# A change to a kernel

A Trainium2 kernel in raw Bass. Each change is traced through the code before it is run; then its result is given, and at the end why.

## The inputs

The reference program's inputs, by name, type and shape:

~~~text
L0_attn_x: float32 [8, 512, 128]
L0_attn_qkv_w: float32 [384, 128]
L0_attn_out_w: float32 [128, 128]
L0_attn_hex_w: float32 [6, 128]
L0_attn_hamming_lambda_logit: float32 []
L0_attn_q6_w: float32 [6, 128]
L0_attn_transforms: float32 [7, 6, 6]
L0_attn_transform_weights: float32 [16, 7]
L0_attn_scale_logit: float32 []
L0_attn_sips_alpha: float32 [1]
L0_attn_sips_beta: float32 [1]
L0_ffn_W_r: float32 [128, 128]
L0_ffn_W_k: float32 [128, 128]
L0_ffn_W_v: float32 [128, 128]
L0_ffn_mu_r: float32 [128]
L0_ffn_mu_k: float32 [128]
~~~

## The kernel

This version passes the check below. Parts that the changes do not touch are left out, as marked.

~~~python
from contextlib import ExitStack
import concourse.bass as bass
from concourse import mybir
from concourse.alu_op_type import AluOpType as ALU
ACT = mybir.ActivationFunctionType
AX = mybir.AxisListType
F32 = mybir.dt.float32
BF16 = mybir.dt.bfloat16
DVE0_ONES = 1
DVE0_BETA = 7
DVE0_WEIGHTS = 11
DVE0_TWMAX = 13
DVE0_TW = 19
DVE0_TWT = 20
DVE0_LATTICE = 21
DVE0_ABS = 22
DVE0_SHIFT = 31
DVE0_END = 38
P = 128
LEVELS = 3
LN_EPS = 1e-5
TEMP = 0.5
QUADS = 4
PAIRS_PER_QUAD = 5
PAIRS = QUADS * PAIRS_PER_QUAD
LAST_OF_GROUP = [1, 1, 3, 3, 4]
PAIR_BUFFERS = 10
PSUM_PAIRS = 3
BIAS_LAG = 1
EXP_LAG = 2
VALUES_LAG = 6
Q, K, J, G = range(4)
PREP_UNITS = {0: ["xT"], 2: ["q"], 3: ["k"], 4: ["F"], 7: ["G"], 9: ["v"]}
POST_UNITS = {1: ["oT0"], 6: ["oT1"], 8: ["aT"], 10: ["y"], 14: ["x1T"], 16: ["kk"], 17: ["rr"], 18: ["kv"]}
ACT_UNITS = {"xT", "q", "k", "F", "kk", "rr"}
def period_uses(post, prep):
    uses = []
    for t in range(PAIRS):
        uses += PREP_UNITS.get(t, []) if prep else []
        uses += POST_UNITS.get(t, []) if post else []
    return uses
class Side:
    def __init__(self, batches):
        self.last = batches - 1
        self.prologue = self.first = period_uses(False, True)
        self.steady = period_uses(True, True)
        self.end = self.epilogue = period_uses(True, False)
    def uses(self, b):
        if not isinstance(b, int):
            return self.steady
        return {-1: self.prologue, 0: self.first, self.last: self.end,
                self.last + 1: self.epilogue}.get(b, self.steady)
    @staticmethod
    def of(uses, act):
        return sum((u in ACT_UNITS) == act for u in uses)
    def start(self, b, act):
        if isinstance(b, int) and b < 1:
            return 0 if b < 0 else self.of(self.prologue, act)
        if isinstance(b, int) and b > self.last:
            return self.start(self.last, act) + self.of(self.end, act)
        return (b - 1) * self.of(self.steady, act) + self.of(self.prologue + self.first, act)
    def through(self, b, use):
        act = use in ACT_UNITS
        uses = self.uses(b)
        return self.start(b, act) + self.of(uses[:uses.index(use) + 1], act)
    def before(self, b, use):
        n = self.uses(b).index(use)
        if n:
            last = self.uses(b)[n - 1]
            return last in ACT_UNITS, self.through(b, last)
        if isinstance(b, int) and b < 0:
            return None
        last = (self.uses(b - 1) if isinstance(b, int) else self.steady)[-1]
        assert last not in ACT_UNITS
        return False, self.start(b, False)
def build(nc, x, qkv_w, out_w, hex_w, lam_logit, q6_w, transforms, transform_weights, scale_logit,
          alpha, beta, w_r, w_k, w_v, mu_r, mu_k, out):
    B, T, D = x.shape
    H, NT = transform_weights.shape
    NB = hex_w.shape[0]
    HD = D // H
    JB = T // P
    assert D == P and H == 4 * QUADS and JB == 4 and B % 2 == 0
    QK_ROWS = LEVELS * LEVELS * HD
    LAT_ROWS = LEVELS * LEVELS * NB
    SHIFT_ROW = 2 * LAT_ROWS
    BIAS_ROWS = SHIFT_ROW + LEVELS
    HEX_J, HEX_I = 32, 96
    NP = HD * 2
    side_units = Side(B)
    with ExitStack() as ctx:
        def sb(name, shape, dt=F32):
            return ctx.enter_context(nc.sbuf_tensor(name, shape, dt))
        def sem(name):
            return ctx.enter_context(nc.semaphore(name))
        raw = ctx.enter_context(nc.psum_tensor("raw", [P, PSUM_PAIRS, 1024], F32))
        side_bank = ctx.enter_context(nc.psum_tensor("side_bank", [P, 512], F32))
        sums = ctx.enter_context(nc.psum_tensor("sums", [P, 512], F32))
        ident = sb("ident", [P, P])
# ... lines 100 to 102 left out
        woT = sb("woT", [P, P])
        w_r_mix = [sb(f"w_r_mix{n}", [P, P]) for n in range(2)]
        w_k_mix = [sb(f"w_k_mix{n}", [P, P]) for n in range(2)]
        w_vT = sb("w_vT", [P, P])
# ... lines 107 to 124 left out
        minus_half = sb("minus_half", [P, JB])
# ... lines 126 to 142 left out
        x_res = sb("x_res", [P, JB, D])
        sums_sb = sb("sums_sb", [P, 2, T])
        den_inv = sb("den_inv", [P, 2, JB, H // 2])
        attnT = sb("attnT", [P, T])
        res = sb("res", [P, JB, D])
        bn = sb("bn", [P, JB, 6])
        mean_var = sb("mean_var", [P, JB, 2])
        var_eps = sb("var_eps", [P, JB])
        rstd = sb("rstd", [P, JB])
        x1 = sb("x1", [P, JB, D])
        attn = x1
        x1T = sb("x1T", [P, 1 + T])
        gated = sb("gated", [P, JB, D])
        k_act = sb("k_act", [P, T])
        r_tanh = sb("r_tanh", [P, JB, D])
        final = sb("final", [P, JB, D])
        scratch = nc.dram_tensor("scratch", [3, LEVELS, P, T], BF16, kind="Internal").ap()
        lattice_i = nc.dram_tensor("lattice_i", [LEVELS, NB * H, T], BF16, kind="Internal").ap()
        hamming_i = nc.dram_tensor("hamming_i", [LEVELS, NB, T], BF16, kind="Internal").ap()
        ones_dram = nc.dram_tensor("ones_dram", [H, LEVELS * T], BF16, kind="Internal").ap()
# ... lines 163 to 175 left out
        scores_done = sem("scores_done")
        exp_done = sem("exp_done")
        mask_done = sem("mask_done")
        pv_done = sem("pv_done")
        sums_read = sem("sums_read")
        dve_unit = sem("dve_unit")
        act_unit = sem("act_unit")
        dve_freed = sem("dve_freed")
        act_freed = sem("act_freed")
        x_in = sem("x_in")
        j_ready = sem("j_ready")
        hi_done, mid_done = sem("hi_done"), sem("mid_done")
        rest_done, lo_done = sem("rest_done"), sem("lo_done")
        SCR_DMAS = [1, 1, 1, 2]
        scr_in = [sem(f"scratch_in{n}") for n in range(4)]
        STACK_DMAS = [1, LEVELS, 2, 1 + LEVELS]
        stack_in = [sem(f"stack_in{n}") for n in range(4)]
        first_qk, first_g, second_in = sem("first_qk_in"), sem("first_g_in"), sem("second_in")
        xres_in = sem("xres_in")
        den_done, attn_done = sem("den_done"), sem("attn_done")
        res_done = sem("res_done")
        bn_done, aggr_done = sem("bn_done"), sem("aggr_done")
        eps_done, rstd_done = sem("eps_done"), sem("rstd_done")
        centred = sem("centred")
        norm_done = sem("norm_done")
        kact_done = sem("kact_done")
        gate_done = sem("gate_done")
        stored = sem("stored")
        passed = sem("passed")
        block = ctx.enter_context(nc.Block())
        def side_place(b, use):
            if isinstance(b, int) and b < 0 and use in ("q", "k"):
                u = "qk".index(use)
                return raw[:, 2, 512 * u:512 * (u + 1)]
            return side_bank[:]
        def pair_units(t):
            quad, p = divmod(t, PAIRS_PER_QUAD)
            if p < 2:
                return [[(4 * quad + r, 0, 0, T)] for r in (2 * p, 2 * p + 1)]
            if p < 4:
                return [[(4 * quad + r, 1, 0, 3 * P), (4 * quad + r, 3, 3 * P, P)] for r in (2 * p - 4, 2 * p - 3)]
            return [[(4 * quad + r, 2, (r % 2) * 2 * P, 2 * P) for r in (2 * u, 2 * u + 1)] for u in range(2)]
        def last_of_group(t):
            quad, p = divmod(t, PAIRS_PER_QUAD)
            return quad * PAIRS_PER_QUAD + LAST_OF_GROUP[p]
        def pair_probs(t):
            return probs[:, t % PAIR_BUFFERS]
        def lagged(b, t, lag):
            return (b, t - lag) if t >= lag else (b - 1, t - lag + PAIRS)
        def stand_alone(eng):
            eng.sem_inc(passed, 1)
        @block.sync
        def _(sp):
# ... lines 229 to 231 left out
            for at, w in ((0, q6_w), (HEX_J, hex_w)):
                sp.dma_start(w_nat[at:at + LEVELS * NB, 7, :],
                             w.unsqueeze(0).broadcast_to([LEVELS, NB, D])).then_inc(s_wf, 16)
            sp.dma_start(w_nat[HEX_I:HEX_I + NB, 7, :], hex_w).then_inc(s_wf, 16)
            sp.dma_start(scal[:, 3:4], beta.partition_broadcast(P)).then_inc(s_beta, 16)
# ... lines 237 to 250 left out
            def to_dram(kind):
                done = scr_in[kind]
                if kind == G:
                    sp.dma_start(lattice_i.rearrange("l p i -> p l i"), parts[0:NB * H, G]).then_inc(done, 16)
                    sp.dma_start(hamming_i.rearrange("l p i -> p l i"),
                                 parts[HEX_I:HEX_I + NB, G]).then_inc(done, 16)
                else:
                    sp.dma_start(scratch[kind].rearrange("l p i -> p l i"), parts[:, kind]).then_inc(done, 16)
            def load_stack(kind, par, ready, heads=(0, H)):
                first, n = heads[0] * T, (heads[1] - heads[0]) * T
                if kind == Q:
                    src = scratch[Q].rearrange("l (d h) i -> (l d) (h i)", h=H)[:, first:first + n]
                    sp.dma_start(q_stack[par][:, first:first + n],
                                 src.unsqueeze(0).broadcast_to([LEVELS, LEVELS * HD, n])).then_inc(ready, 16)
                for level in range(LEVELS):
                    r, ham = level * LEVELS * HD, LAT_ROWS + level * LEVELS * NB
                    if kind == K:
                        src = scratch[K, level].rearrange("(d h) i -> d (h i)", h=H)[:, first:first + n]
                        sp.dma_start(k_stack[par][r:r + LEVELS * HD, first:first + n],
                                     src.unsqueeze(0).broadcast_to([LEVELS, HD, n])).then_inc(ready, 16)
                    if kind == G:
                        src = hamming_i.rearrange("l e i -> (l e) i").unsqueeze(1)
                        sp.dma_start(i_stack[par][ham:ham + LEVELS * NB, first:first + n].rearrange(
                                         "e (h i) -> e h i", i=T),
                                     src.broadcast_to([LEVELS * NB, n // T, T])).then_inc(ready, 16)
                if kind == J:
                    for at, row in ((0, 0), (LAT_ROWS, HEX_J)):
                        sp.dma_start(j_stack[par][at:at + LAT_ROWS, :],
                                     scratch[J][:, row:row + LEVELS * NB, :]).then_inc(ready, 16)
                if kind == G:
                    src = lattice_i.rearrange("l (e h) i -> (l e) (h i)", h=H)[:, first:first + n]
                    sp.dma_start(i_stack[par][0:LAT_ROWS, first:first + n],
                                 src.unsqueeze(0).broadcast_to([LEVELS, LEVELS * NB, n])).then_inc(ready, 16)
            def stacks(n, par):
                for kind in (Q, K, J, G):
                    sp.wait_ge(lo_done, 4 * n + kind + 1)
                    stand_alone(sp)
                    sp.wait_ge(stack_in[kind], 16 * STACK_DMAS[kind] * n)
                    to_dram(kind)
                if not (isinstance(n, int) and n < 2):
                    sp.wait_ge(raw_ready, PAIRS * (n - 1))
                    stand_alone(sp)
                    sp.wait_ge(bias_ready, PAIRS * (n - 1))
                for kind in (Q, K, J, G):
                    sp.wait_ge(scr_in[kind], 16 * SCR_DMAS[kind] * (n + 1))
                    load_stack(kind, par, stack_in[kind])
# ... lines 297 to 306 left out
                sp.wait_ge(scr_in[J], 16)
                load_stack(J, 0, stack_in[J])
                sp.wait_ge(scr_in[G], 16 * SCR_DMAS[G])
                load_stack(G, 0, first_g, (0, 4))
                sp.wait_ge(s_consts, 1)
                for n in range(2):
                    sp.dma_start(j_stack[n][SHIFT_ROW:BIAS_ROWS, :], shift_row).then_inc(s_const_rows, 16)
                for kind in (Q, K, G):
                    load_stack(kind, 0, second_in, (4, 8))
                for kind in (Q, K, G):
                    load_stack(kind, 0, stack_in[kind], (8, H))
            def period(b, par, post, prep):
                if post:
                    sp.wait_ge(dve_freed, side_units.start(b, False))
                    stand_alone(sp)
                    sp.dma_start(x_res[:], x[b - 1].rearrange("(n p) c -> p n c", p=P)).then_inc(xres_in, 16)
                if prep:
                    stacks(b + 1, 1 - par)
                if post:
                    store(b - 1)
            def store(n):
                sp.wait_ge(norm_done, 2 * (n + 1))
                stand_alone(sp)
                sp.dma_start(out[n].rearrange("(n p) c -> p n c", p=P), final[:]).then_inc(stored, 16)
                sp.wait_ge(stored, 16 * (n + 1))
                stand_alone(sp)
            first_stacks()
            period(0, 0, False, True)
            with sp.Fori(1, B - 2, 2) as i:
                period(i, 1, True, True)
                period(i + 1, 0, True, True)
            period(B - 1, 1, True, False)
            sp.wait_ge(dve_freed, side_units.start(B - 1, False) + side_units.of(side_units.end, False))
            sp.dma_start(x_res[:], x[B - 1].rearrange("(n p) c -> p n c", p=P)).then_inc(xres_in, 16)
            store(B - 1)
        @block.tensor
        def _(pe):
            def mm(o, lhsT, rhs, start=True, stop=True, **kw):
                return nc.tensor.matmul(o, lhsT, rhs, start=start, stop=stop, **kw)
            def scores(b, par, t):
                first = isinstance(b, int) and b == 0
                if first and t == 0:
                    pe.wait_ge(first_qk, 16 * (1 + LEVELS))
                elif first and t == PAIRS_PER_QUAD:
                    pe.wait_ge(second_in, 16 * (1 + LEVELS + 1 + LEVELS))
                elif t == (2 * PAIRS_PER_QUAD if first else 0):
                    pe.wait_ge(stack_in[Q], 16 * STACK_DMAS[Q] * (b + 1))
                    pe.wait_ge(stack_in[K], 16 * STACK_DMAS[K] * (b + 1))
                if first and t < PSUM_PAIRS:
                    pe.wait_ge(s_dve0, DVE0_END if t else DVE0_WEIGHTS)
                else:
                    before = t - PSUM_PAIRS if t >= PSUM_PAIRS else \
                        max(o for o in range(PAIRS) if o % PSUM_PAIRS == t) - PAIRS
                    pe.wait_ge(scores_done, PAIRS * b + before + 1)
                for u, bank in enumerate(pair_units(t)):
                    for h, jb, at, n in bank:
# ... lines 363 to 366 left out
            def biases(b, par, t):
                first = isinstance(b, int) and b == 0
                if t == 0:
                    pe.wait_ge(stack_in[J], 16 * STACK_DMAS[J] * (b + 1))
                if first and t == 0:
                    pe.wait_ge(first_g, 16 * (1 + LEVELS))
                    pe.wait_ge(s_const_rows, 16 * 4)
                elif t == (2 * PAIRS_PER_QUAD if first else 0):
                    pe.wait_ge(stack_in[G], 16 * STACK_DMAS[G] * (b + 1))
                pe.wait_ge(tanh_done, PAIRS * b + t + 1)
                for u, bank in enumerate(pair_units(t)):
                    for h, jb, at, n in bank:
                        last = mm(raw[:, t % PSUM_PAIRS, 512 * u + at:512 * u + at + n],
                                  j_stack[par][:, jb * P:(jb + 1) * P],
                                  i_stack[par][:, h * T + jb * P:(h + 1) * T])
                last.then_inc(bias_ready, 1)
            def weighted(b, par, t):
                quad, p = divmod(t, PAIRS_PER_QUAD)
                k, s = divmod(quad, 2)
                pe.wait_ge(mask_done, PAIRS * b + last_of_group(t) + 1)
                if t == 0:
                    pe.wait_ge(mid_done, 4 * (b + 1))
                if t == PAIRS // 2 or (t == 0 and not (isinstance(b, int) and b == 0)):
                    pe.wait_ge(sums_read, 2 * b + k)
                first_pair = last_of_group(t) - (1 if p < 4 else 0)
                def head(r, a, z):
                    return pair_probs(first_pair + (r // 2 if p < 4 else 0))[:, r % 2 if p < 4 else r // 2, a:z]
                jb, first, cols_of = [
                    (0, 0, lambda r: head(r, 0, T // 2)), (0, T // 2, lambda r: head(r, T // 2, T)),
                    (1, P, lambda r: head(r, 0, 3 * P)), (3, 3 * P, lambda r: head(r, 3 * P, T)),
                    (2, 2 * P, lambda r: head(r, (r % 2) * 2 * P, (r % 2 + 1) * 2 * P))][p]
                for r in range(4):
                    rhs = cols_of(r)
                    last = mm(sums[32 * r:32 * r + 32, first:first + rhs.shape[-1]],
                              values[par][:, jb, 4 * quad + r, :], rhs, start=(s == 0 and p == 0),
                              stop=(s == 1 and p == PAIRS_PER_QUAD - 1), skip_group_check=True)
                last.then_inc(pv_done, 1)
            def four(o, lhsT, rhs):
                for n in range(JB):
                    last = mm(o[:, n * P:(n + 1) * P], lhsT[:, n * P:(n + 1) * P], rhs)
                return last
            def four_transposes(o, src):
                for n in range(JB):
                    last = nc.tensor.transpose(o[:, n * P:(n + 1) * P], src(n), ident[:])
                return last
            def side(b, use):
                nx, pv = b + 1, b - 1
                o = side_place(b, use)
                before = side_units.before(b, use)
                if use == "F" and isinstance(b, int) and b < 0:
                    pe.wait_ge(act_freed, side_units.through(b, "xT"))
                elif before:
                    pe.wait_ge(act_freed if before[0] else dve_freed, before[1])
                done = act_unit if use in ACT_UNITS else dve_unit
                if use == "xT":
                    pe.wait_ge(x_in, 16 * (nx + 1))
                    last = four_transposes(o, lambda n: x_nat[:, n, :])
                elif use in ("q", "k"):
                    pe.wait_ge(act_freed, side_units.through(b, "xT"))
                    last = mm(o, wqT[:] if use == "q" else wkT[:], xT[:])
                elif use == "F":
                    last = mm(o, w_fT[:], xT[:])
                elif use == "v":
                    last = four(o, xT, wvT[:])
                elif use == "G":
                    pe.wait_ge(act_freed, side_units.through(b, "F"))
                    last = mm(o, lat_map[:], feats[:])
                elif use in ("oT0", "oT1"):
                    k = int(use[-1])
                    pe.wait_ge(sums_read, 2 * pv + 1 + k)
                    last = four_transposes(o, lambda n: sums_sb[:, k, n * P:(n + 1) * P])
                elif use == "aT":
                    pe.wait_ge(dve_freed, side_units.through(b, "oT1"))
                    last = four_transposes(o, lambda n: attn[:, n, :])
                elif use == "y":
                    pe.wait_ge(dve_freed, side_units.through(b, "aT"))
                    last = four(o, attnT, woT[:])
                elif use == "x1T":
                    pe.wait_ge(norm_done, 2 * pv + 1)
                    last = four_transposes(o, lambda n: x1[:, n, :])
                elif use == "kk":
                    pe.wait_ge(dve_freed, side_units.through(b, "x1T"))
                    mm(o, w_k_mix[0][:], x1T[:, 1:1 + T], stop=False)
                    last = mm(o, w_k_mix[1][:], x1T[:, 0:T], start=False)
                elif use == "rr":
                    pe.wait_ge(dve_freed, side_units.through(b, "x1T"))
                    for n in range(JB):
                        mm(o[:, n * P:(n + 1) * P], x1T[:, 1 + n * P:1 + (n + 1) * P], w_r_mix[0][:], stop=False)
                        last = mm(o[:, n * P:(n + 1) * P], x1T[:, n * P:(n + 1) * P], w_r_mix[1][:], start=False)
                elif use == "kv":
                    pe.wait_ge(kact_done, pv + 1)
                    last = four(o, k_act, w_vT[:])
                last.then_inc(done, 1)
            def period(b, par, post, prep):
                for t in range(PAIRS):
                    def ahead():
                        if t + 1 < PAIRS:
                            scores(b, par, t + 1)
                        elif prep:
                            scores(b + 1, 1 - par, 0)
                    def lag(stage, lag):
                        if t >= lag or post:
                            batch, pair = lagged(b, t, lag)
                            stage(batch, par if t >= lag else 1 - par, pair)
                    lag(biases, BIAS_LAG)
                    for use in (PREP_UNITS.get(t, []) if prep else []) + (POST_UNITS.get(t, []) if post else []):
                        side(b, use)
                    lag(weighted, VALUES_LAG)
                    ahead()
            def transposed(out, names):
                for n, src in enumerate(names):
                    last = nc.tensor.transpose(out[:, n * P:(n + 1) * P], src, ident[:])
                return last
# ... lines 480 to 482 left out
            pe.wait_ge(s_wf, 16 * 3)
            transposed(raw[:, 0], [w_nat[:, n, :] for n in (0, 1, 7, 2)]).then_inc(s_wT, 1)
            pe.wait_ge(s_dve0, DVE0_WEIGHTS)
            for use in ("q", "k", "F"):
                side(-1, use)
            pe.wait_ge(s_dve0, DVE0_TW)
            nc.tensor.transpose(raw[0:NT, 1, 0:H], tw[:], ident[0:H, 0:H]).then_inc(s_twT, 1)
            pe.wait_ge(s_dve0, DVE0_TWT)
            for e in range(NB):
                last = mm(raw[0:NB, 1, 512 + e * H:512 + (e + 1) * H],
                          tr_sb[:].rearrange("t (d e) -> t d e", e=NB)[:, :, e], twT[:])
            last.then_inc(s_lat, 1)
            pe.wait_ge(s_dve0, DVE0_LATTICE)
            side(-1, "G")
            pe.wait_ge(s_dve0, DVE0_ABS)
            mm(raw[:, 1, 0:H], ones[0:NB, 0:P], lat_abs[:]).then_inc(s_bound, 1)
            side(-1, "v")
            scores(0, 0, 0)
            pe.wait_ge(s_w_late, 16 * 6)
            pe.wait_ge(s_zero, 2)
            transposed(raw[:, 2], [wo_perm] + [w_nat[:, n, :] for n in (4, 5, 6)]).then_inc(s_wT, 1)
            period(0, 0, False, True)
            with pe.Fori(1, B - 2, 2) as i:
                period(i, 1, True, True)
                period(i + 1, 0, True, True)
            period(B - 1, 1, True, False)
            for t in range(PAIRS - BIAS_LAG, PAIRS):
                biases(B - 1, 1, t)
            for t in range(PAIRS - VALUES_LAG, PAIRS):
                weighted(B - 1, 1, t)
            for t in sorted(POST_UNITS):
                for use in POST_UNITS[t]:
                    side(B, use)
        @block.scalar
        def _(act):
            def tanh(b, t):
                act.wait_ge(raw_ready, PAIRS * b + t + 1)
                if not (isinstance(b, int) and b == 0 and t < PAIR_BUFFERS):
                    act.wait_ge(pv_done, PAIRS * b + last_of_group(t) - PAIR_BUFFERS + 1)
                nc.scalar.activation(pair_probs(t), raw[:, t % PSUM_PAIRS, :].rearrange("p (u i) -> p u i", u=2),
                                     ACT.Tanh).then_inc(tanh_done, 1)
            def exp(b, t):
                act.wait_ge(scores_done, PAIRS * b + t + 1)
                nc.scalar.activation(pair_probs(t), pair_probs(t), ACT.Exp).then_inc(exp_done, 1)
            def side(b, use):
                nx, pv = b + 1, b - 1
                early = isinstance(b, int) and b < 0
                o = side_place(b, use)
                act.wait_ge(act_unit, side_units.through(b, use))
                if use == "xT":
                    ins = nc.scalar.activation(xT[:], o, ACT.Copy)
                elif use in ("q", "k"):
                    kind = Q if use == "q" else K
                    if early:
                        act.wait_ge(s_dve0, DVE0_BETA)
                    else:
                        act.wait_ge(lo_done, 4 * (nx - 1) + kind + 1)
                    ins = nc.scalar.activation(whole[:, kind, :], o, ACT.Copy,
                                               scale=cols[:, 2:3] if use == "q" else 1.0)
                elif use == "F":
                    if not early:
                        act.wait_ge(j_ready, nx)
                    ins = nc.scalar.activation(feats[:], o, ACT.Tanh)
                elif use == "kk":
                    ins = nc.scalar.activation(k_act[:], o, ACT.Relu)
                elif use == "rr":
                    ins = nc.scalar.activation(r_tanh[:].rearrange("p n c -> p (n c)"), o, ACT.Tanh, scale=0.5)
                ins.then_inc(act_freed, 1)
                if use == "kk":
                    act.wait_ge(act_freed, side_units.through(b, "kk"))
                    nc.scalar.activation(k_act[:], k_act[:], ACT.Square).then_inc(kact_done, 1)
            def sides(b, t, post, prep):
                for use in (PREP_UNITS.get(t, []) if prep else []) + (POST_UNITS.get(t, []) if post else []):
                    if use in ACT_UNITS:
                        side(b, use)
            def period(b, par, post, prep):
                if prep:
                    act.wait_ge(act_unit, side_units.start(b, True))
                    act.dma_start(x_nat[:], x[b + 1].rearrange("(n p) c -> p n c", p=P)).then_inc(x_in, 16)
                for t in range(PAIRS):
                    tanh(b, t)
                    if t >= EXP_LAG or post:
                        exp(*lagged(b, t, EXP_LAG))
                    sides(b, t, post, prep)
            side(-1, "xT")
            side(-1, "q")
            act.wait_ge(s_small, 16 * 5)
            nc.scalar.activation(tanhs[:], scal[:, 0:2], ACT.Tanh, scale=0.5).then_inc(s_tanhs, 1)
            act.wait_ge(s_dve0, DVE0_TWMAX)
            nc.scalar.activation(tw_exp[:], tw[:], ACT.Exp, bias=tw_max[:], scale=1.0 / TEMP,
                                 accum_out=tw_sum[:]).then_inc(s_twexp, 1)
            side(-1, "k")
            side(-1, "F")
            act.wait_ge(s_dve0, DVE0_SHIFT)
            nc.scalar.activation(shift_row, shift_col[0:1].broadcast_to([1, LEVELS, T]),
                                 ACT.Copy).then_inc(s_consts, 1)
            period(0, 0, False, True)
            with act.Fori(1, B - 2, 2) as i:
                period(i, 1, True, True)
                period(i + 1, 0, True, True)
            period(B - 1, 1, True, False)
            for t in range(PAIRS - EXP_LAG, PAIRS):
                exp(B - 1, t)
            for t in sorted(POST_UNITS):
                for use in POST_UNITS[t]:
                    if use in ACT_UNITS:
                        side(B, use)
        @block.gpsimd
        def _(pool):
            nc.gpsimd.memset(ident[:], 0.0).then_inc(s_pool0, 1)
            pool.wait_ge(s_pool0, 1)
            nc.gpsimd.affine_select(out=ident[:], in_=ident[:], compare_op=ALU.not_equal, fill=1.0, base=0,
                                    pattern=[[-1, P]], channel_multiplier=1).then_inc(s_ident, 1)
            for n in range(2):
                nc.gpsimd.memset(values[n][:], 0.0).then_inc(s_pool0, 1)
            pool.wait_ge(s_pool0, 3)
            for n in range(2):
                for s in range(2):
                    v = values[n][:].rearrange("p j (k s r) m -> p (j k) s r m", k=2, s=2)
                    nc.gpsimd.memset(v[:, :, s, :, NP * s + HD], 1.0).then_inc(s_pool0, 1)
            def mask(b, t):
                v, p = pair_probs(t), t % PAIRS_PER_QUAD
                if p < 4:
                    blocks = [v[:, :, 0:P]] + ([v[:, :, 3 * P:T]] if p >= 2 else [])
                else:
                    blocks = [v.rearrange("p u (r i) -> p (u r) i", r=2)[:, :, 0:P]]
                pool.wait_ge(exp_done, PAIRS * b + t + 1)
                stand_alone(pool)
                for v in blocks:
                    last = nc.gpsimd.affine_select(out=v, in_=v, compare_op=ALU.is_ge, fill=0.0, base=0,
                                                   pattern=[[0, v.shape[1]], [1, P]], channel_multiplier=-1)
                last.then_inc(mask_done, 1)
            def rest(n, kind):
                pool.wait_ge(hi_done, 4 * n + kind + 1)
                w = whole[:, kind, :]
                nc.gpsimd.tensor_tensor(w, w, parts[:, kind, 0, :], ALU.subtract).then_inc(rest_done, 1)
            def lo(n, kind):
                pool.wait_ge(mid_done, 4 * n + kind + 1)
                nc.gpsimd.tensor_tensor(parts[:, kind, 2, :], whole[:, kind, :], parts[:, kind, 1, :],
                                        ALU.subtract).then_inc(lo_done, 1)
            def inv_std(n, which):
                m = 2 * n + which
                pool.wait_ge(aggr_done, JB * (m + 1))
                stand_alone(pool)
                nc.gpsimd.tensor_scalar(var_eps[:], mean_var[:, :, 1], LN_EPS, None, ALU.add).then_inc(eps_done, 1)
                pool.wait_ge(eps_done, m + 1)
                nc.gpsimd.tensor_tensor(rstd[:], var_eps[:], minus_half[:], ALU.pow).then_inc(rstd_done, 1)
            def norm(n, which):
                dst, m = x1 if which == 0 else final, 2 * n + which
                nc.gpsimd.tensor_tensor(dst[:], res[:], mean_var[:, :, 0:1].broadcast_to([P, JB, D]),
                                        ALU.subtract).then_inc(centred, 1)
                pool.wait_ge(rstd_done, m + 1)
                pool.wait_ge(centred, m + 1)
                nc.gpsimd.tensor_tensor(dst[:], dst[:], rstd[:].unsqueeze(2).broadcast_to([P, JB, D]),
                                        ALU.mult).then_inc(norm_done, 1)
            PREP = {4: [(rest, Q)], 5: [(rest, K)], 6: [(rest, J)], 7: [(lo, Q)], 8: [(lo, K), (rest, G)], 9: [(lo, J)], 10: [(lo, G)]}
            POST = {11: [(inv_std, 0)], 12: [(norm, 0)], 19: [(inv_std, 1), (norm, 1)]}
            def period(b, par, post, prep):
                for t in range(PAIRS):
                    if t >= EXP_LAG or post:
                        mask(*lagged(b, t, EXP_LAG))
                    for stage, *a in PREP.get(t, []) if prep else []:
                        stage(b + 1, *a)
                    for stage, *a in POST.get(t, []) if post else []:
                        stage(b - 1, *a)
            for kind in (K, J):
                rest(0, kind)
                lo(0, kind)
            period(0, 0, False, True)
            with pool.Fori(1, B - 2, 2) as i:
                period(i, 1, True, True)
                period(i + 1, 0, True, True)
            period(B - 1, 1, True, False)
            for t in range(PAIRS - EXP_LAG, PAIRS):
                mask(B - 1, t)
            for t in sorted(POST):
                for stage, *a in POST[t]:
                    stage(B - 1, *a)
        @block.vector
        def _(dve):
            made = [0]
            def link(ins):
                made[0] += 1
                ins.then_inc(s_dve0, 1)
                dve.wait_ge(s_dve0, made[0])
            def mark(value):
                assert made[0] == value, (made[0], value)
            v = nc.vector
            def main(b, t):
                dve.wait_ge(bias_ready, PAIRS * b + t + 1)
                dve.wait_ge(tanh_done, PAIRS * b + t + 1)
                o = pair_probs(t)
                v.scalar_tensor_tensor(out=o, in0=o, scalar=scal[:, 2:3],
                                       in1=raw[:, t % PSUM_PAIRS, :].rearrange("p (u i) -> p u i", u=2),
                                       op0=ALU.mult, op1=ALU.add).then_inc(scores_done, 1)
            def unit(b, use):
                dve.wait_ge(dve_unit, side_units.through(b, use))
                return side_bank[:]
            def hi(n, kind):
                if kind in (Q, K):
                    dve.wait_ge(act_freed, side_units.through(n - 1, "qk"[kind]))
                elif kind == G:
                    dve.wait_ge(dve_freed, side_units.through(n - 1, "G"))
                else:
                    dve.wait_ge(j_ready, n + 1)
                if not (isinstance(n, int) and n == 0):
                    dve.wait_ge(scr_in[kind], 16 * SCR_DMAS[kind] * n)
                v.tensor_copy(parts[:, kind, 0, :], whole[:, kind, :]).then_inc(hi_done, 1)
            def mid(n, kind):
                dve.wait_ge(rest_done, 4 * n + kind + 1)
                v.tensor_copy(parts[:, kind, 1, :], whole[:, kind, :]).then_inc(mid_done, 1)
            def values_in(n):
                o = unit(n - 1, "v")
                if isinstance(n, int) and n < 2:
                    dve.wait_ge(s_pool0, 3 + 4)
                else:
                    dve.wait_ge(pv_done, PAIRS * (n - 1))
                for s in range(2):
                    dst = values[parity[0]][:].rearrange("p j (k s r) m -> p (j k) s r m", k=2, s=2)
                    src = o.rearrange("p (j s r d) -> p j s r d", s=2, r=4, d=HD)
                    last = v.tensor_copy(dst[:, :, s, :, NP * s:NP * s + HD], src[:, :, s])
                last.then_inc(dve_freed, 1)
            def features_j(n):
                dve.wait_ge(act_freed, side_units.through(n - 1, "F"))
                if not (isinstance(n, int) and n == 0):
                    dve.wait_ge(lo_done, 4 * n)
                v.tensor_scalar(whole[:, J, :], feats[:], j_scale[:], None, ALU.mult).then_inc(j_ready, 1)
            def features_i(n):
                v.tensor_copy(whole[:, G, :], unit(n - 1, "G")).then_inc(dve_freed, 1)
            def sums_out(n, k):
                dve.wait_ge(pv_done, PAIRS * n + (k + 1) * PAIRS // 2)
                v.tensor_copy(sums_sb[:, k, :], sums[:]).then_inc(sums_read, 1)
            def normalise(n, k):
                o = unit(n + 1, f"oT{k}").rearrange("p (n q m) -> p n q m", n=JB, m=NP)
                v.reciprocal(den_inv[:, k], o[:, :, :, HD]).then_inc(den_done, 1)
                dve.wait_ge(den_done, 2 * n + k + 1)
                dst = attn[:].rearrange("p n (k q d) -> p n k q d", k=2, d=HD)[:, :, k]
                v.tensor_tensor(dst, o[:, :, :, 0:HD],
                                den_inv[:, k].unsqueeze(3).broadcast_to([P, JB, H // 2, HD]),
                                ALU.mult).then_inc(dve_freed, 1)
            def attn_out(n):
                v.tensor_copy(attnT[:], unit(n + 1, "aT")).then_inc(dve_freed, 1)
            def stats(n, which):
                if which == 0:
                    dve.wait_ge(dve_freed, side_units.through(n + 1, "y"))
                else:
                    dve.wait_ge(gate_done, n + 1)
                for blk in range(JB):
                    v.bn_stats(bn[:, blk, :], res[:, blk, :]).then_inc(bn_done, 1)
                dve.wait_ge(bn_done, JB * (2 * n + which + 1))
                stand_alone(dve)
                for blk in range(JB):
                    v.bn_aggr(mean_var[:, blk, :], bn[:, blk, :]).then_inc(aggr_done, 1)
            def residual(n):
                o = unit(n + 1, "y").rearrange("p (n c) -> p n c", n=JB)
                dve.wait_ge(xres_in, 16 * (n + 1))
                v.tensor_tensor(res[:], o, x_res[:], ALU.add).then_inc(dve_freed, 1)
            def x1_out(n):
                v.tensor_copy(x1T[:, 1:1 + T], unit(n + 1, "x1T")).then_inc(dve_freed, 1)
            def gate(n):
                o = unit(n + 1, "kv").rearrange("p (n c) -> p n c", n=JB)
                dve.wait_ge(act_freed, side_units.through(n + 1, "rr"))
                v.scalar_tensor_tensor(out=gated[:], in0=r_tanh[:], scalar=1.0, in1=o, op0=ALU.add,
                                       op1=ALU.mult).then_inc(dve_freed, 1)
                dve.wait_ge(dve_freed, side_units.through(n + 1, "kv"))
                v.scalar_tensor_tensor(out=res[:], in0=gated[:], scalar=0.5, in1=x1[:], op0=ALU.mult,
                                       op1=ALU.add).then_inc(gate_done, 1)
            PREP = {2: [(hi, Q)], 3: [(hi, K)], 4: [(features_j,)], 5: [(hi, J)], 6: [(mid, Q)], 7: [(features_i,), (hi, G), (mid, K)], 8: [(mid, J)], 9: [(values_in,), (mid, G)]}
            POST = {1: [(normalise, 0)], 6: [(normalise, 1)], 8: [(attn_out,)], 10: [(residual,), (stats, 0)], 14: [(x1_out,)], 18: [(gate,)], 19: [(stats, 1)]}
            def period(b, par, post, prep):
                parity[0] = 1 - par
                for t in range(PAIRS):
                    if t == 5 and post:
                        sums_out(b - 1, 1)
                    if t == 5 + PAIRS // 2:
                        sums_out(b, 0)
                    if t >= BIAS_LAG or post:
                        main(*lagged(b, t, BIAS_LAG))
                    for stage, *a in PREP.get(t, []) if prep else []:
                        stage(b + 1, *a)
                    for stage, *a in POST.get(t, []) if post else []:
                        stage(b - 1, *a)
            def rest_here(kind):
                dve.wait_ge(hi_done, kind + 1)
                dve.wait_ge(rest_done, kind) if kind else None
                w = whole[:, kind, :]
                v.tensor_tensor(w, w, parts[:, kind, 0, :], ALU.subtract).then_inc(rest_done, 1)
            def lo_here(kind):
                dve.wait_ge(mid_done, kind + 1)
                dve.wait_ge(lo_done, kind) if kind else None
                v.tensor_tensor(parts[:, kind, 2, :], whole[:, kind, :], parts[:, kind, 1, :],
                                ALU.subtract).then_inc(lo_done, 1)
# ... lines 775 to 851 left out
                    last = v.tensor_copy(dst, src)
            last.then_inc(s_zero, 1)
            link(v.tensor_scalar(mu_prev[:], mu[:], -1.0, 1.0, ALU.mult, ALU.add))
            dve.wait_ge(s_wT, 2)
            link(v.tensor_copy(woT[:], raw[:, 2, 0:P]))
            for n, w in enumerate((w_r_mix, w_k_mix)):
                src = raw[:, 2, (n + 1) * P:(n + 2) * P]
                link(v.tensor_scalar(w[0][:], src, mu[:, n:n + 1], None, ALU.mult))
                link(v.tensor_scalar(w[1][:], src, mu_prev[:, n:n + 1], None, ALU.mult))
            link(v.tensor_copy(w_vT[:], raw[:, 2, 3 * P:4 * P]))
            mark(DVE0_END)
            period(0, 0, False, True)
            with dve.Fori(1, B - 2, 2) as i:
                period(i, 1, True, True)
                period(i + 1, 0, True, True)
            period(B - 1, 1, True, False)
            for t in range(PAIRS - BIAS_LAG, PAIRS):
                main(B - 1, t)
            sums_out(B - 1, 1)
            for t in sorted(POST):
                for stage, *a in POST[t]:
                    stage(B - 1, *a)
INPUTS = ["L0_attn_x", "L0_attn_qkv_w", "L0_attn_out_w", "L0_attn_hex_w", "L0_attn_hamming_lambda_logit",
          "L0_attn_q6_w", "L0_attn_transforms", "L0_attn_transform_weights", "L0_attn_scale_logit",
          "L0_attn_sips_alpha", "L0_attn_sips_beta", "L0_ffn_W_r", "L0_ffn_W_k", "L0_ffn_W_v", "L0_ffn_mu_r",
          "L0_ffn_mu_k"]
def kernel(**inputs):
    import numpy as np
    import concourse.bacc as bacc
    from concourse import mybir as types
    from concourse.bass_utils import run_bass_kernel_spmd
    nc = bacc.Bacc("TRN2", target_bir_lowering=False, num_devices=1,
                   dynamic_dma_scratch_size=8192)
    arrays, args = {}, []
    for name in INPUTS:
        a = np.ascontiguousarray(inputs[name])
        a = a.reshape(a.shape or (1,))
        arrays[f"in_{name}"] = a
        args.append(nc.dram_tensor(f"in_{name}", a.shape, types.dt.from_np(a.dtype), kind="ExternalInput").ap())
    shape = inputs["L0_attn_x"].shape
    out = nc.dram_tensor("out", shape, types.dt.float32, kind="ExternalOutput").ap()
# ... lines 893 to 895 left out
~~~

## The check

Each version is built for the chip and then run in the instruction-level simulator with its race detector on. The run must end, and the outputs must be finite and agree with the reference within bounds. A version can fail by a data race, a semaphore race, a deadlock, NaN or inf, wrong values, a read of memory that it has not written, or a refusal by the build. The simulator fills memory that was never written with NaN and refuses most reads of bytes that still belong to an earlier tile.

## Change 1, to the kernel above

~~~diff
--- before.py
+++ after.py
@@ -201,6 +201,11 @@
         kact_done = sem("kact_done")
         gate_done = sem("gate_done")
         stored = sem("stored")
+        TAIL = ("first_sums_T", "den", "attn_first", "sums", "sums_T", "attn", "attn_T", "attn_T_out", "y", "res",
+                "bn", "aggr", "rstd", "x1", "x1_T", "x1_T_out", "kk", "rr", "relu", "kact", "sig", "kv", "gated",
+                "res2", "bn2", "aggr2", "rstd2", "final")
+        tail = {name: sem(f"tail_{name}") for name in TAIL}
+        HALVES = [(range(2 * n, 2 * n + 2), slice(2 * n, 2 * n + 2), slice(2 * n * P, (2 * n + 2) * P)) for n in range(2)]
         passed = sem("passed")
         block = ctx.enter_context(nc.Block())
         def side_place(b, use):
@@ -322,6 +327,9 @@
                     sp.dma_start(x_res[:], x[b - 1].rearrange("(n p) c -> p n c", p=P)).then_inc(xres_in, 16)
                 if prep:
                     stacks(b + 1, 1 - par)
+                if post and not prep:
+                    sp.wait_ge(dve_freed, side_units.through(b, "y"))
+                    sp.dma_start(x_res[:], x[b].rearrange("(n p) c -> p n c", p=P)).then_inc(xres_in, 16)
                 if post:
                     store(b - 1)
             def store(n):
@@ -336,9 +344,10 @@
                 period(i, 1, True, True)
                 period(i + 1, 0, True, True)
             period(B - 1, 1, True, False)
-            sp.wait_ge(dve_freed, side_units.start(B - 1, False) + side_units.of(side_units.end, False))
-            sp.dma_start(x_res[:], x[B - 1].rearrange("(n p) c -> p n c", p=P)).then_inc(xres_in, 16)
-            store(B - 1)
+            for half, (_, bs, _) in enumerate(HALVES):
+                sp.wait_ge(tail["final"], half + 1)
+                sp.dma_start(out[B - 1].rearrange("(n p) c -> p n c", p=P)[:, bs], final[:, bs]).then_inc(stored, 16)
+            sp.wait_ge(stored, 16 * (B + 1))
         @block.tensor
         def _(pe):
             def mm(o, lhsT, rhs, start=True, stop=True, **kw):
@@ -508,11 +517,49 @@
             period(B - 1, 1, True, False)
             for t in range(PAIRS - BIAS_LAG, PAIRS):
                 biases(B - 1, 1, t)
+            def transposes(o, src, blocks):
+                for n in blocks:
+                    last = nc.tensor.transpose(o[:, n * P:(n + 1) * P], src(n), ident[:])
+                return last
+            pe.wait_ge(sums_read, 2 * B - 1)
+            pe.wait_ge(scores_done, PAIRS * B - 2)
+            transposes(raw[:, 2, 0:512], lambda n: sums_sb[:, 0, n * P:(n + 1) * P],
+                       range(JB)).then_inc(tail["first_sums_T"], 1)
             for t in range(PAIRS - VALUES_LAG, PAIRS):
                 weighted(B - 1, 1, t)
-            for t in sorted(POST_UNITS):
-                for use in POST_UNITS[t]:
-                    side(B, use)
+            pe.wait_ge(scores_done, PAIRS * B)
+            for half, (blocks, _, _) in enumerate(HALVES):
+                pe.wait_ge(tail["sums"], half + 1)
+                transposes(raw[:, 2, 512:1024], lambda n: sums_sb[:, 1, n * P:(n + 1) * P],
+                           blocks).then_inc(tail["sums_T"], 1)
+            for half, (blocks, _, _) in enumerate(HALVES):
+                pe.wait_ge(tail["attn_first"], 1)
+                pe.wait_ge(tail["attn"], half + 1)
+                transposes(raw[:, 0, 0:512], lambda n: attn[:, n, :], blocks).then_inc(tail["attn_T"], 1)
+            for half, (blocks, _, _) in enumerate(HALVES):
+                pe.wait_ge(tail["attn_T_out"], half + 1)
+                for n in blocks:
+                    last = mm(raw[:, 0, 512 + n * P:512 + (n + 1) * P], attnT[:, n * P:(n + 1) * P], woT[:])
+                last.then_inc(tail["y"], 1)
+            for half, (blocks, _, _) in enumerate(HALVES):
+                pe.wait_ge(tail["x1"], half + 1)
+                transposes(raw[:, 1, 0:512], lambda n: x1[:, n, :], blocks).then_inc(tail["x1_T"], 1)
+            for half, (blocks, _, cs) in enumerate(HALVES):
+                pe.wait_ge(tail["x1_T_out"], half + 1)
+                now, prev = slice(cs.start + 1, cs.stop + 1), cs
+                o = raw[:, 1, 512 + cs.start:512 + cs.stop]
+                mm(o, w_k_mix[0][:], x1T[:, now], stop=False)
+                mm(o, w_k_mix[1][:], x1T[:, prev], start=False).then_inc(tail["kk"], 1)
+                for n in blocks:
+                    o = side_bank[:, n * P:(n + 1) * P]
+                    mm(o, x1T[:, 1 + n * P:1 + (n + 1) * P], w_r_mix[0][:], stop=False)
+                    last = mm(o, x1T[:, n * P:(n + 1) * P], w_r_mix[1][:], start=False)
+                last.then_inc(tail["rr"], 1)
+            for half, (blocks, _, _) in enumerate(HALVES):
+                pe.wait_ge(tail["kact"], half + 1)
+                for n in blocks:
+                    last = mm(raw[:, 2, n * P:(n + 1) * P], k_act[:, n * P:(n + 1) * P], w_vT[:])
+                last.then_inc(tail["kv"], 1)
         @block.scalar
         def _(act):
             def tanh(b, t):
@@ -583,10 +630,22 @@
             period(B - 1, 1, True, False)
             for t in range(PAIRS - EXP_LAG, PAIRS):
                 exp(B - 1, t)
-            for t in sorted(POST_UNITS):
-                for use in POST_UNITS[t]:
-                    if use in ACT_UNITS:
-                        side(B, use)
+            for half, (_, _, cs) in enumerate(HALVES):
+                act.wait_ge(tail["attn_T"], half + 1)
+                nc.scalar.activation(attnT[:, cs], raw[:, 0, cs], ACT.Copy).then_inc(tail["attn_T_out"], 1)
+            for half, (_, _, cs) in enumerate(HALVES):
+                act.wait_ge(tail["x1_T"], half + 1)
+                nc.scalar.activation(x1T[:, cs.start + 1:cs.stop + 1], raw[:, 1, cs],
+                                     ACT.Copy).then_inc(tail["x1_T_out"], 1)
+            for half, (_, bs, cs) in enumerate(HALVES):
+                act.wait_ge(tail["kk"], half + 1)
+                nc.scalar.activation(k_act[:, cs], raw[:, 1, 512 + cs.start:512 + cs.stop],
+                                     ACT.Relu).then_inc(tail["relu"], 1)
+                act.wait_ge(tail["relu"], half + 1)
+                nc.scalar.activation(k_act[:, cs], k_act[:, cs], ACT.Square).then_inc(tail["kact"], 1)
+                act.wait_ge(tail["rr"], half + 1)
+                nc.scalar.activation(r_tanh[:, bs, :], side_bank[:, cs].rearrange("p (n c) -> p n c", c=D), ACT.Tanh,
+                                     scale=0.5).then_inc(tail["sig"], 1)
         @block.gpsimd
         def _(pool):
             nc.gpsimd.memset(ident[:], 0.0).then_inc(s_pool0, 1)
@@ -643,7 +702,7 @@
                         mask(*lagged(b, t, EXP_LAG))
                     for stage, *a in PREP.get(t, []) if prep else []:
                         stage(b + 1, *a)
-                    for stage, *a in POST.get(t, []) if post else []:
+                    for stage, *a in POST.get(t, []) if post and (prep or t < PAIRS - 1) else []:
                         stage(b - 1, *a)
             for kind in (K, J):
                 rest(0, kind)
@@ -655,9 +714,16 @@
             period(B - 1, 1, True, False)
             for t in range(PAIRS - EXP_LAG, PAIRS):
                 mask(B - 1, t)
-            for t in sorted(POST):
-                for stage, *a in POST[t]:
-                    stage(B - 1, *a)
+            inv_std(B - 2, 1)
+            norm(B - 2, 1)
+            for after, done, m in (("aggr", "rstd", 2 * B - 2), ("aggr2", "rstd2", 2 * B)):
+                for half, (_, bs, _) in enumerate(HALVES):
+                    pool.wait_ge(tail[after], 2 * (half + 1))
+                    nc.gpsimd.tensor_scalar(var_eps[:, bs], mean_var[:, bs, 1], LN_EPS, None,
+                                            ALU.add).then_inc(eps_done, 1)
+                    pool.wait_ge(eps_done, m + half + 1)
+                    nc.gpsimd.tensor_tensor(rstd[:, bs], var_eps[:, bs], minus_half[:, bs],
+                                            ALU.pow).then_inc(tail[done], 1)
         @block.vector
         def _(dve):
             made = [0]
@@ -867,10 +933,58 @@
             period(B - 1, 1, True, False)
             for t in range(PAIRS - BIAS_LAG, PAIRS):
                 main(B - 1, t)
-            sums_out(B - 1, 1)
-            for t in sorted(POST):
-                for stage, *a in POST[t]:
-                    stage(B - 1, *a)
+            def split_heads(o):
+                return o.rearrange("p (n q m) -> p n q m", n=JB, m=NP)
+            def divide(k, bs, o, made, done):
+                v.reciprocal(den_inv[:, k, bs], o[:, bs, :, HD]).then_inc(tail["den"], 1)
+                dve.wait_ge(tail["den"], made)
+                dst = attn[:].rearrange("p n (k q d) -> p n k q d", k=2, d=HD)[:, bs, k]
+                v.tensor_tensor(dst, o[:, bs, :, 0:HD],
+                                den_inv[:, k, bs].unsqueeze(3).broadcast_to([P, bs.stop - bs.start, H // 2, HD]),
+                                ALU.mult).then_inc(tail[done], 1)
+            def tail_stats(half, blocks, res_name, bn_name, aggr_name):
+                dve.wait_ge(tail[res_name], half + 1)
+                for n in blocks:
+                    v.bn_stats(bn[:, n, :], res[:, n, :]).then_inc(tail[bn_name], 1)
+                dve.wait_ge(tail[bn_name], 2 * (half + 1))
+                for n in blocks:
+                    v.bn_aggr(mean_var[:, n, :], bn[:, n, :]).then_inc(tail[aggr_name], 1)
+            def tail_norm(half, blocks, rstd_name, dst, done):
+                dve.wait_ge(tail[rstd_name], half + 1)
+                for n in blocks:
+                    last = v.tensor_scalar(dst[:, n, :], res[:, n, :], mean_var[:, n, 0:1], rstd[:, n:n + 1],
+                                           ALU.subtract, ALU.mult)
+                last.then_inc(tail[done], 1)
+            dve.wait_ge(tail["first_sums_T"], 1)
+            divide(0, slice(0, JB), split_heads(raw[:, 2, 0:512]), 1, "attn_first")
+            dve.wait_ge(pv_done, PAIRS * B)
+            for half, (_, _, cs) in enumerate(HALVES):
+                v.tensor_copy(sums_sb[:, 1, cs], sums[:, cs]).then_inc(tail["sums"], 1)
+            for half, (_, bs, _) in enumerate(HALVES):
+                dve.wait_ge(tail["sums_T"], half + 1)
+                divide(1, bs, split_heads(raw[:, 2, 512:1024]), half + 2, "attn")
+            dve.wait_ge(xres_in, 16 * B)
+            dve.wait_ge(norm_done, 2 * (B - 1))
+            for half, (blocks, bs, cs) in enumerate(HALVES):
+                dve.wait_ge(tail["y"], half + 1)
+                y = raw[:, 0, 512:1024].rearrange("p (n c) -> p n c", c=D)
+                v.tensor_tensor(res[:, bs], y[:, bs], x_res[:, bs], ALU.add).then_inc(tail["res"], 1)
+                tail_stats(half, blocks, "res", "bn", "aggr")
+            for half, (blocks, _, _) in enumerate(HALVES):
+                tail_norm(half, blocks, "rstd", x1, "x1")
+            for half, (blocks, bs, cs) in enumerate(HALVES):
+                dve.wait_ge(tail["sig"], half + 1)
+                dve.wait_ge(tail["kv"], half + 1)
+                kv = raw[:, 2, 0:512].rearrange("p (n c) -> p n c", c=D)
+                v.scalar_tensor_tensor(out=gated[:, bs], in0=r_tanh[:, bs], scalar=1.0, in1=kv[:, bs], op0=ALU.add,
+                                       op1=ALU.mult).then_inc(tail["gated"], 1)
+                dve.wait_ge(tail["gated"], half + 1)
+                v.scalar_tensor_tensor(out=res[:, bs], in0=gated[:, bs], scalar=0.5, in1=x1[:, bs], op0=ALU.mult,
+                                       op1=ALU.add).then_inc(tail["res2"], 1)
+                tail_stats(half, blocks, "res2", "bn2", "aggr2")
+            dve.wait_ge(stored, 16 * (B - 1))
+            for half, (blocks, _, _) in enumerate(HALVES):
+                tail_norm(half, blocks, "rstd2", final, "final")
 INPUTS = ["L0_attn_x", "L0_attn_qkv_w", "L0_attn_out_w", "L0_attn_hex_w", "L0_attn_hamming_lambda_logit",
           "L0_attn_q6_w", "L0_attn_transforms", "L0_attn_transform_weights", "L0_attn_scale_logit",
           "L0_attn_sips_alpha", "L0_attn_sips_beta", "L0_ffn_W_r", "L0_ffn_W_k", "L0_ffn_W_v", "L0_ffn_mu_r",
~~~

### Trace

1. Hunks in order.
- Adds 28 `tail_*` semaphores and `HALVES`: blocks {0,1} with columns 0:256, blocks {2,3} with columns 256:512.
- SP `period`: in the last period, a second load of `x_res` after `dve_freed >= through(b, "y")`.
- SP end: two half stores of `final` gated by `tail["final"]`, then `stored >= 16*(B+1)`.
- PE end: the epilogue `side(B, use)` is replaced by half-wise work in `raw[:,2]`, `raw[:,0]`, `raw[:,1]` and `side_bank`.
- ACT end: half-wise reads of `raw[:,0,cs]`, `raw[:,1,cs]`, `raw[:,1,512+cs]`, `side_bank[:,cs]`.
- Pool `period`: skips t = 19 POST stages in the last period.
- Pool end: `inv_std(B-2,1)`, `norm(B-2,1)`, then half-wise `var_eps`, `rstd`.
- DVE end: `divide`, half copies of `sums`, residual, stats, norm, gate.

2. Banks. `raw` is [128, 3, 1024] fp32, 4 KiB per slot, so each `raw[:, s, 0:512]` and `raw[:, s, 512:1024]` is one 2 KiB bank. A half is 256 columns, 1 KiB, on all 128 partitions. Both halves of one region therefore lie in the same bank and the same quadrants. The Trainium skill, "PSUM — Partial Sum Buffer", states that two different engines on one bank and quadrant collide even at disjoint columns, and that guards must go by bank, not by address.

3. Second `x_res` load. It waits for the DVE unit "y" of period B-1, which is `residual(B-2)`, the last reader of the old `x_res`. That residual waited `xres_in >= 16*(B-1)`, so the earlier load had landed. Loads: one per period 1..B-1 plus this one gives B, and DVE waits `xres_in >= 16 * B`. Counts agree.

4. Does the first transpose into `raw[:, 2, 0:512]` overwrite a live score pair? Slot 2 holds pairs t with t % 3 = 2; the last is t = 17. `main(B-1, 17)` raises `scores_done` to 20(B-1)+18 = 20B-2, which is `pe.wait_ge(scores_done, PAIRS * B - 2)`. The ACT reader `tanh(17)` is covered because `main` waits `tanh_done`. `sums_read >= 2B-1` is `sums_out(B-1, 0)`: batches 0..B-2 give 2(B-1), plus one. That access is safe. Pairs 18 and 19 in slots 0 and 1 are covered by `scores_done >= PAIRS * B`.

5. `divide(0, ...)` writes `attn`, which is `x1`. The last reader of `x1` for batch B-2 is the second instruction of `gate(B-2)` on DVE, and `stats(B-2,1)` waits `gate_done >= B-1` on DVE before the tail. PE's `x1T` transposes finished before `x1_out`. Ordered. `sums_sb[:, 1]` was last read by PE's "oT1" in period B-1, consumed by `normalise(B-2,1)` through `dve_unit`. `pv_done >= 20B` covers all writes of `sums`.

6. The bank `raw[:, 2, 512:1024]`, run by hand.
- DVE: copy A (`sums_sb[:,1,0:256]`) sets `sums` = 1; copy B (256:512) sets `sums` = 2.
- PE half 0: waits `sums >= 1`, writes columns 512:768, sets `sums_T` = 1.
- PE half 1: waits `sums >= 2` only, writes columns 768:1024, sets `sums_T` = 2.
- DVE half 0: `dve.wait_ge(tail["sums_T"], 1)`, then `v.reciprocal(den_inv[:, 1, 0:2], o[:, 0:2, :, HD])` and the multiply read columns 512:768.
Is DVE's half-0 read ordered against PE's half-1 write? DVE waits for `sums_T >= 1`, which says nothing of the second pair of transposes. PE's half 1 waits for copy B, which comes before the reciprocal on DVE, so it says nothing of the reciprocal. PE's wait on `tail["attn"]` comes only in the next loop. No semaphore links the two. The bytes are disjoint but the bank and quadrants are the same: a TensorE write against a VectorE read. Timing makes the overlap likely, since PE starts half 1 right after half 0, the moment the DVE is released.

7. Contrast with the removed code: `side()` waited `act_freed` or `dve_freed` of the previous unit before any write to `side_bank`, and the reader waited for the whole unit. Those waits went with the removed block, and the tail has no whole-bank replacement.

8. The same shape recurs later.
- `raw[:, 0, 0:512]`: PE half 1 waits `attn >= 2`; ACT copies `raw[:, 0, 0:256]` after `attn_T >= 1`. Unordered.
- `raw[:, 0, 512:1024]`: PE half 1 waits `attn_T_out >= 2`; DVE's add reads half 0 after `y >= 1`. Unordered.
- `raw[:, 1, 0:512]` (`x1_T`), `raw[:, 1, 512:1024]` (`kk` against Relu), `side_bank` (`rr` against Tanh), `raw[:, 2, 0:512]` (`kv` against the gate): each has the half-1 write free to run beside the half-0 read.

9. Semaphore counts. `den`: 1, 2, 3, each waited straight after its increment. `eps_done`: batches 0..B-2 give 2(B-1) once `inv_std(B-2,1)` has run, so waits 2B-1, 2B, then 2B+1, 2B+2 match. `stored`: B-1 full stores plus two halves gives 16(B+1); the final wait needs both. `dve.wait_ge(stored, 16*(B-1))` is `store(B-2)`, since the half stores follow `tail["final"]`. `bn`, `aggr` waits of 2 and 4 match two increments per half.

10. Deadlock from the moved Pool stages? `inv_std(B-2,1)` waits `aggr_done` from `stats(B-2,1)` at t = 19 of DVE's last period, which does not depend on Pool's tail. It follows `mask(B-1,19)`, which needs `exp_done` from `main(B-1,19)`; DVE issues that before any tail wait. `norm_done >= 2(B-1)` then releases both `store(B-2)` and DVE's write of `res`. No cycle forms.

11. SBUF hand-offs. `kk` half 1 reads `x1T[:, 256:512]`, whose column 256 is written by half 0's copy and covered by `x1_T_out >= 2`. Column 0 of `x1T` is set in lines left out and is read unchanged. Pool's tail write of `var_eps` and `rstd` follows `aggr`, which follows `norm_done`. Second-round `mean_var` writes follow `kv`, which descends from `x1` of both halves through PE's waits. `r_tanh` and `k_act` of batch B-2: `gate(B-2)` precedes the DVE tail, which feeds ACT's writes. Final `kv` into `raw[:, 2, 0:512]` follows `attn_first`.

12. Operands. Pool touches only SBUF. Each DVE instruction takes at most one PSUM tensor input. The two pointer scalars of `tail_norm` are both fp32. The `kk` and `rr` groups close before the next `start=True` in their bank. 28 more semaphores on roughly 60 stay under the 256 on the core, of which some are reserved.

13. Weighing. Counts, values and progress hold, so a deadlock or semaphore race is not expected. The fault left is the half-wise sharing of single PSUM banks between TensorE and another engine with no ordering, present on every schedule as a missing edge. It is first met at `raw[:, 2, 512:1024]`, step 6, and repeats in step 8. The bytes are disjoint, so a detector working only by address would let it through; a bank conflict counts as a race in this check. The forecast is a data race.

Verdict before the run: it fails with a data race (chance of passing: 17 in 100).

### Result

The version failed with a data race.

~~~text
PsumBankConflict: PSUM bank conflict (core 0): DVE READ(raw) and the earlier PE WRITE(raw) both use PSUM bank 5, partitions 0-31, and nothing orders them: the earlier instruction is PE instruction #2022 and engine DVE is only synchronized with PE instructions through #2020.
Prior Instruction I-1925 :  PE Matmult out=[dt.float32@raw_set+2944:[[3072, 128], [1, 128]]] in=[dt.float32@ident_set:[[128, 128], [1, 128]], dt.float32@sums_sb_set+896:[[1024, 128], [1, 128]]] start_tensor_calc=True stop_tensor_calc=True is_transpose=True tile_size=(128, 128) tile_position=(0, 0)  update:S[tail_sums_T]++1
Current Instruction I-3987 : DVE Reciprocal wait:S[tail_sums_T]>=1 out=[dt.float32@den_inv_set+32:[[64, 128], [1, 16]]] in=[dt.float32@raw_set+2568:[[3072, 128], [16, 16]]]  update:S[tail_den]++1
~~~

## Trying a fix

Steps 6 and 8 already found this. The waiting DVE Reciprocal, released by `tail_sums_T` >= 1, reads half 0 of bank 5; PE instruction #2022, a half-1 transpose of `sums_sb`, writes that bank. DVE knows PE only through #2020. Six other banks or bank uses share the slip.

~~~diff
--- before.py
+++ after.py
@@ -531,4 +531,6 @@
             for half, (blocks, _, _) in enumerate(HALVES):
                 pe.wait_ge(tail["sums"], half + 1)
+                if half:
+                    pe.wait_ge(tail["attn"], 1)
                 transposes(raw[:, 2, 512:1024], lambda n: sums_sb[:, 1, n * P:(n + 1) * P],
                            blocks).then_inc(tail["sums_T"], 1)
@@ -536,7 +538,11 @@
                 pe.wait_ge(tail["attn_first"], 1)
                 pe.wait_ge(tail["attn"], half + 1)
+                if half:
+                    pe.wait_ge(tail["attn_T_out"], 1)
                 transposes(raw[:, 0, 0:512], lambda n: attn[:, n, :], blocks).then_inc(tail["attn_T"], 1)
             for half, (blocks, _, _) in enumerate(HALVES):
                 pe.wait_ge(tail["attn_T_out"], half + 1)
+                if half:
+                    pe.wait_ge(tail["res"], 1)
                 for n in blocks:
                     last = mm(raw[:, 0, 512 + n * P:512 + (n + 1) * P], attnT[:, n * P:(n + 1) * P], woT[:])
@@ -544,11 +550,17 @@
             for half, (blocks, _, _) in enumerate(HALVES):
                 pe.wait_ge(tail["x1"], half + 1)
+                if half:
+                    pe.wait_ge(tail["x1_T_out"], 1)
                 transposes(raw[:, 1, 0:512], lambda n: x1[:, n, :], blocks).then_inc(tail["x1_T"], 1)
             for half, (blocks, _, cs) in enumerate(HALVES):
                 pe.wait_ge(tail["x1_T_out"], half + 1)
+                if half:
+                    pe.wait_ge(tail["relu"], 1)
                 now, prev = slice(cs.start + 1, cs.stop + 1), cs
                 o = raw[:, 1, 512 + cs.start:512 + cs.stop]
                 mm(o, w_k_mix[0][:], x1T[:, now], stop=False)
                 mm(o, w_k_mix[1][:], x1T[:, prev], start=False).then_inc(tail["kk"], 1)
+                if half:
+                    pe.wait_ge(tail["sig"], 1)
                 for n in blocks:
                     o = side_bank[:, n * P:(n + 1) * P]
@@ -558,4 +570,6 @@
             for half, (blocks, _, _) in enumerate(HALVES):
                 pe.wait_ge(tail["kact"], half + 1)
+                if half:
+                    pe.wait_ge(tail["gated"], 1)
                 for n in blocks:
                     last = mm(raw[:, 2, n * P:(n + 1) * P], k_act[:, n * P:(n + 1) * P], w_vT[:])
~~~

Each half-1 PE write now follows the last half-0 read of its bank, in all seven places, and each awaited increment depends only on half-0 results or earlier PE work, so no cycle forms. Semaphore totals do not change. The remaining risk is a second fault that the first conflict hid, in an SBUF hand-off or a semaphore order of the tail; the recount finds none, so a pass is likely. Chance of passing: 84 in 100.

The patched version passed the check.

The message and the pass together show that bank 5 lacked an edge from the DVE's half-0 read to PE's half-1 write; no run tested the six later waits alone, and the patched version was not run on a chip. The patch cures the fault and gives up the overlap of half-1 PE writes with half-0 reads of a bank. The forecast's "depends only on half-0 results or earlier PE work" is false: `tail["res"]` also follows `xres_in` and `norm_done`, though neither closes a cycle.

## Why change 1 failed

The rule comes from the Trainium skill, "PSUM — Partial Sum Buffer": two engines must be ordered per bank and quadrant, not per address. Before the change, `side()` waited on `act_freed` or `dve_freed` before each write to `side_bank` except the very first, which has no earlier reader, and readers waited for the whole unit.

By that page, an overlap on a chip raises `PSUM_COLLISION` (status 1004) and can corrupt the read; not run on a chip.

The trace in hindsight. Step 6 decided it, with the bank rule of step 2: it named the bank and both accesses that the message reports. The result settles the doubt of step 13: this check catches a bank conflict even where the bytes are disjoint. The six repeats in step 8 hold on the code, though the failing run stopped before reporting them; the patched version orders all six with waits on PE. Step 6's remark on timing was not tested. Step 10 is loose in one link: `exp_done` comes from ACT's `exp(B-1, 19)`, which waits for the `scores_done` of `main(B-1, 19)`; its conclusion that no cycle forms stands. Step 11 (column 0 of `x1T`) and step 12 ("roughly 60" semaphores) rested on left-out lines.

To carry over. When a change splits a PSUM stage into column halves so that TensorE writes one half while ScalarE or VectorE reads the other, work out the 2 KiB bank of each half. Halves in one bank and quadrant must be moved to different banks or quadrants, or need a semaphore that orders the read of one half and the write of the other: either the write waits for the read, or the reader waits for the writes of both halves. The same holds for accesses by ScalarE and VectorE to one bank and quadrant.
